# A change to a kernel

A Trainium2 kernel in raw Bass. Each change is traced through the code before it is run; then its result is given, and at the end why.

## The inputs

From the reference program:

~~~python
kernel_name = 'mk_gnn_preln_d2_gnn_r8_9fa53c'
~~~

The reference program's inputs, by name, type and shape:

~~~text
x: float32 [6250, 128]
src: int32 [206250]
dst: int32 [206250]
edge_attr_128: float32 [206250, 128]
edge_attr_4: float32 [206250, 4]
L0_gnn_t_emb: float32 [512]
L0_gnn_c1_w1: float32 [260, 128]
L0_gnn_c1_b1: float32 [128]
L0_gnn_c1_g: float32 [128]
L0_gnn_c1_bt: float32 [128]
L0_gnn_c1_w2: float32 [128, 128]
L0_gnn_c1_b2: float32 [128]
L0_gnn_c2_w1: float32 [260, 128]
L0_gnn_c2_b1: float32 [128]
L0_gnn_c2_g: float32 [128]
L0_gnn_c2_bt: float32 [128]
L0_gnn_c2_w2: float32 [128, 128]
L0_gnn_c2_b2: float32 [128]
L0_gnn_tm_w: float32 [512, 128]
L0_gnn_tm_b: float32 [128]
L0_gnn_n1_g: float32 [128]
L0_gnn_n1_b: float32 [128]
L0_gnn_n2_g: float32 [128]
L0_gnn_n2_b: float32 [128]
L0_gnn_qw: float32 [128, 128]
L0_gnn_qb: float32 [128]
L0_gnn_kw: float32 [128, 128]
L0_gnn_kb: float32 [128]
L0_gnn_vw: float32 [128, 128]
L0_gnn_vb: float32 [128]
L0_gnn_ew: float32 [4, 8]
L0_gnn_eb: float32 [8]
L0_gnn_ow: float32 [128, 128]
L0_gnn_ob: float32 [128]
L0_gnn_an_g: float32 [128]
L0_gnn_an_b: float32 [128]
L1_gnn_W_src: float32 [128, 128]
L1_gnn_W_dst: float32 [128, 128]
L1_gnn_W_edge: float32 [128, 128]
L1_gnn_attn_src: float32 [4, 32]
L1_gnn_attn_dst: float32 [4, 32]
L1_gnn_attn_edge: float32 [4, 32]
~~~

## The kernel

This version passes the check below. Parts that the changes do not touch are left out, as marked.

~~~python
import numpy as np
from contextlib import ExitStack
import concourse.bass as bass
from concourse import mybir
F32, BF16, I32 = mybir.dt.float32, mybir.dt.bfloat16, mybir.dt.int32
ALU, ACT, AX = mybir.AluOpType, mybir.ActivationFunctionType, mybir.AxisListType
ACT_ENGINE, SP_ENGINE = mybir.EngineType.Activation, mybir.EngineType.SP
P = 128
N = 6250
E = 206250
NBLK = -(-N // P)
NP = NBLK * P
NW = NP + P
GB = 7
NGRP = NBLK // GB
GW = GB * P
QT = 4
BT = 16
BQ = BT // QT
QE, BE = QT * P, BT * P
NB = -(-E // BE)
T = NB * BT
# ... lines 23 to 29 stand in the diff
H0, D0 = 8, 16
H1, D1 = 4, 32
NS = 8
MR = 32
SMW = MR + NS
EPS = 1e-5
BIG = 1e30
SKIP = 1e6
MAGIC = float(0x5F3759DF)
HEAD = 64
class Batch:
    def __init__(self, q, c):
        self.q, self.c = q, c
        self.i = q * RB + c
    def next(self):
        return Batch(self.q, self.c + 1) if self.c + 1 < RB else Batch(self.q + 1, 0)
    def quad(self, k):
        return self.i * BQ + k
def done(eng, sem, n):
    if not isinstance(n, int) or n > 0:
        eng.wait_ge(sem, n + HEAD)
def settle(eng, passed):
    eng.sem_inc(passed, 1)
def run_batches(eng, step):
    with eng.Fori(0, BODY) as j:
        for c in range(RB):
            b = Batch(j, c)
# ... lines 57 to 62 stand in the diff
    def __call__(self, ins):
        self.n += 1
        ins.then_inc(self.sem, 1)
        self.eng.wait_ge(self.sem, self.base + self.n)
def bc(ap, shape):
    return ap.to_broadcast(shape)
def rsqrt(nc, link, x, y, a):
    yi, xi = y.bitcast(I32), x.bitcast(I32)
    link(nc.vector.tensor_scalar(yi, xi, 1, None, ALU.logical_shift_right))
    link(nc.vector.tensor_scalar(yi, yi, -1.0, MAGIC, ALU.mult, ALU.add))
    for _ in range(3):
        link(nc.vector.tensor_tensor(a, y, y, ALU.mult))
        link(nc.vector.scalar_tensor_tensor(a, a, -0.5, x, ALU.mult, ALU.mult))
        link(nc.vector.scalar_tensor_tensor(y, a, 1.5, y, ALU.add, ALU.mult))
def group_norm(nc, link, h, sq, mean, rstd, tmp, gamma, beta, width):
    G = GW // width
    h, sq = h[:, :, :], sq[:, :, :]
# ... lines 80 to 93 left out
class Stage:
    def __init__(self, nc, name):
        self.nc, self.name, self.ctx, self.sems = nc, name, ExitStack(), []
        self.passed = self.sem("passed")
# ... lines 98 to 104 left out
    def sb(self, name, shape, dt=F32):
        return self.ctx.enter_context(self.nc.sbuf_tensor(f"{self.name}_{name}", shape, dt))
    def ps(self, name, shape):
        return self.ctx.enter_context(self.nc.psum_tensor(f"{self.name}_{name}", shape, F32))
    def sem(self, name):
        s = self.nc.alloc_semaphore(f"{self.name}_{name}")
        self.sems.append(s)
        return s
def prepare(nc, w, C, D):
    with Stage(nc, "prep") as st:
        dst_b = st.sb("dst_b", [NB, P * BT], I32)
        dst_r = st.sb("dst_r", [NB, BE], I32)
        n0_b = st.sb("n0_b", [NB, BT], I32)
        rel_c = st.sb("rel_c", [NB, 2, P * BT])
        rel_f = st.sb("rel_f", [NB, BE])
        rel_h = st.sb("rel_h", [NB, BE], BF16)
        mask = st.sb("mask", [NB, BT, P + 1])
        iota_i = st.sb("iota_i", [P, P], I32)
# ... lines 123 to 129 stand in the diff
        te_row = st.sb("te_row", [1, P])
        mean = st.sb("mean", [P, 16])
        wg = st.sb("wg", [P, 3, P])
        attn = st.sb("attn", [P, 3])
        head = st.sb("head", [P, H1])
        abd = st.sb("abd", [P, 3, H1])
        p_te, p_teb = st.ps("p_te", [P, 512]), st.ps("p_teb", [P, 512])
        p_w = st.ps("p_w", [P, 512])
        p_a = st.ps("p_a", [P, 512])
        loaded, cols_stored, stored = st.sem("loaded"), st.sem("cols_stored"), st.sem("stored")
        pool_made, dve_made, chain = st.sem("pool_made"), st.sem("dve_made"), st.sem("chain")
        temb_ready, te_ready, teb_ready = st.sem("temb_ready"), st.sem("te_ready"), st.sem("teb_ready")
        te_copied, wt_ready, heads_ready = st.sem("te_copied"), st.sem("wt_ready"), st.sem("heads_ready")
# ... lines 143 to 147 left out
        for l in (1, 2):
            loads += [(C[f"wab{l}"][:, 0, :], w[f"c{l}_w1"][0:P, :]), (C[f"wab{l}"][:, 1, :], w[f"c{l}_w1"][P:2 * P, :]),
                      (C[f"wc{l}"][0:ED, :], w[f"c{l}_w1"][2 * P:2 * P + ED, :]),
                      (C[f"wc{l}"][ED:ED + 1, :], w[f"c{l}_b1"].unsqueeze(0)), (C[f"w2{l}"][:, :], w[f"c{l}_w2"])]
        loads += [(C["wq"][:, :], w["qw"]), (C["wkv"][:, 0, :], w["kw"]), (C["wkv"][:, 1, :], w["vw"]),
                  (C["wo"][:, :], w["ow"]), (C["we"][0:ED, :], w["ew"]), (C["we"][ED:ED + 1, :], w["eb"].unsqueeze(0))]
        for n in ROWS:
            loads.append((C["rows"][:, ROWS.index(n), :], w[n].unsqueeze(0).to_broadcast([P, P])))
        for n, s in enumerate(("src", "dst", "edge")):
            loads += [(wg[:, n, :], w["W_" + s]),
                      (attn[:, n:n + 1], w["attn_" + s].rearrange("h d -> (h d)").unsqueeze(1))]
        block = st.ctx.enter_context(nc.Block())
        @block.sync
        def _(sp):
# ... lines 162 to 170 stand in the diff
            sp.wait_ge(dve_made, 1)
            sp.dma_start(D["cols"].rearrange("b p (a t) -> b a p t", a=2)[:, 0, :, :],
                         rel_c[:, 0, :].rearrange("b (p t) -> b p t", t=BT)).then_inc(stored, 16)
            sp.dma_start(D["cols"].rearrange("b p (a t) -> b a p t", a=2)[:, 1, :, :],
                         rel_c[:, 1, :].rearrange("b (p t) -> b p t", t=BT)).then_inc(stored, 16)
            sp.dma_start(D["places"], rel_h[:, :]).then_inc(stored, 16)
# ... lines 177 to 183 stand in the diff
            pool.memset(head[:, :], 1.0).then_inc(pool_made, 1)
            pool.memset(zero[:, :], 0.0).then_inc(pool_made, 1)
            pool.memset(C["expand"][:, :, :], 1.0).then_inc(pool_made, 1)
            pool.iota(iota_i[:, :], pattern=[[1, P]], base=0, channel_multiplier=0).then_inc(pool_made, 1)
            pool.iota(iota_pi[:, :], pattern=[[1, 1]], base=0, channel_multiplier=1).then_inc(pool_made, 1)
            pool.wait_ge(pool_made, 6)
            pool.affine_select(out=C["ident"][:, :], in_=C["ident"][:, :], compare_op=ALU.not_equal, fill=1.0,
                               base=0, pattern=[[-1, P]], channel_multiplier=1).then_inc(pool_made, 1)
            pool.affine_select(out=head[:, :], in_=head[:, :], compare_op=ALU.is_ge, fill=0.0,
                               base=0, pattern=[[-D1, H1]], channel_multiplier=1).then_inc(pool_made, 1)
            for n, (first, width) in enumerate(((0, D0), (0, D1), (H1, D1))):
                e = C["expand"][:, n, :]
                pool.affine_select(out=e, in_=e, compare_op=ALU.is_ge, fill=0.0, base=width * (MR + first),
                                   pattern=[[1, P]], channel_multiplier=-width).then_inc(pool_made, 1)
            pool.wait_ge(pool_made, 11)
            pool.affine_select(out=head[:, :], in_=head[:, :], compare_op=ALU.is_ge, fill=0.0,
                               base=D1 - 1, pattern=[[D1, H1]], channel_multiplier=-1).then_inc(pool_made, 1)
            for n, (first, width) in enumerate(((0, D0), (0, D1), (H1, D1))):
                e = C["expand"][:, n, :]
                pool.affine_select(out=e, in_=e, compare_op=ALU.is_ge, fill=0.0, base=width - 1 - width * (MR + first),
                                   pattern=[[-1, P]], channel_multiplier=width).then_inc(pool_made, 1)
        @block.scalar
        def _(act):
            act.wait_ge(loaded, 16 * len(loads))
            act.activation(temb[:, :], temb[:, :], ACT.Silu).then_inc(temb_ready, 1)
        @block.tensor
        def _(pe):
            pe.wait_ge(loaded, 16 * len(loads))
            pe.wait_ge(temb_ready, 1)
            for c in range(4):
                mm = nc.tensor.matmul(p_te[0:1, 0:P], temb[:, c:c + 1], tmw[:, c, :], start=c == 0, stop=c == 3)
            mm.then_inc(te_ready, 1)
            pe.wait_ge(dve_made, 2)
            pe.wait_ge(pool_made, 15)
            nc.tensor.matmul(p_teb[:, 0:P], C["ones"][0:1, :], te_row[:, :], start=True, stop=True).then_inc(teb_ready, 1)
            for n in range(3):
                nc.tensor.transpose(p_w[:, n * P:(n + 1) * P], wg[:, n, :], C["ident"][:, :])
                mm = nc.tensor.matmul(p_a[:, n * H1:(n + 1) * H1], wg[:, n, :], abd[:, n, :], start=True, stop=True)
            mm.then_inc(wt_ready, 1)
        @block.vector
        def _(dve):
            link = Chain(dve, chain)
            dve.wait_ge(pool_made, 6)
            dve.wait_ge(loaded, 16 * len(loads))
# ... lines 228 to 243 left out
            nc.vector.engine_nop().then_inc(dve_made, 1) if False else dve.sem_inc(dve_made, 1)
# ... lines 245 to 259 left out
            dve.sem_inc(dve_made, 1)
# ... lines 261 to 270 left out
FOLDED = {"fold1": P + 1, "fold2": P, "fold3": P + SMW, "fold4": 2 * P + SMW}
def row(C, name):
    return C["rows"][:, ROWS.index(name), :]
def conv_edges(nc, l, w, C, D, acc, first, count, first_count):
# ... lines 275 to 278 left out
    with Stage(nc, f"conv{l}") as st:
# ... lines 280 to 288 left out
        sq = st.sb("sq", [P, 2, QE])
# ... lines 290 to 295 left out
        meta_landed = [st.sem(f"meta_landed{c}") for c in range(RB)]
        gath_landed = [st.sem(f"gath_landed{n}") for n in range(GQ)]
        win_landed = [st.sem(f"win_landed{n}") for n in range(WQ)]
        places_landed = [st.sem(f"places_landed{n}") for n in range(PQ)]
        hotT_ready, hot_ready, var_ready, normed, u_ready = (
            st.sem(n) for n in ("hotT_ready", "hot_ready", "var_ready", "normed", "u_ready"))
        scaled, newton, stds_ready = st.sem("scaled"), st.sem("newton"), st.sem("stds_ready")
        z_ready, sums_ready, counts_ready = st.sem("z_ready"), st.sem("sums_ready"), st.sem("counts_ready")
        sq_ready, m_ready, sums_copied, sums_freed, counts_copied, counts_freed = (
            st.sem(n) for n in ("sq_ready", "m_ready", "sums_copied", "sums_freed", "counts_copied", "counts_freed"))
        cleared = st.sem("cleared")
        META = 3 * 16
        NEWTON = 12
        block = st.ctx.enter_context(nc.Block())
# ... lines 310 to 341 left out
        def _(pool):
            def gather(b, *_):
                pool.wait_ge(meta_landed[b.c], (b.q + 1) * META)
                for k in range(BQ):
                    done(pool, z_ready, b.quad(k) - GQ + 1)
                    settle(pool, st.passed)
                    for t in range(QT):
                        pool.indirect_dma_start(
                            gath[:, b.c * BQ + k, t, :], None, b_table,
                            bass.IndirectOffsetOnAxis(ap=idx[:, b.c, k * QT + t:k * QT + t + 1], axis=0))\
                            .then_inc(gath_landed[b.c * BQ + k], 16)
            run_batches(pool, gather)
        @block.tensor
        def _(pe):
            pe.sem_inc(z_ready, HEAD)
            pe.sem_inc(sums_ready, HEAD)
            pe.sem_inc(counts_ready, HEAD)
# ... lines 359 to 387 left out
            def step(b, nxt, after):
                for k in range(BQ):
                    if nxt and k + 1 < BQ:
                        pre_activation(nxt, k + 1)
                    elif after:
                        pre_activation(after, 0)
                    sum_up(b, k)
# ... lines 395 to 399 left out
        def _(act):
            for s in (sq_ready, m_ready, sums_copied, sums_freed, counts_copied, counts_freed):
                act.sem_inc(s, HEAD)
            def square(b, k):
# ... lines 404 to 406 left out
                act.activation(sq[:, s2, :], z[(b.c * BQ + k) % ZQ][:, :], ACT.Square, scale=D0 ** -0.5).then_inc(sq_ready, 1)
            def copies(b, k, starts):
# ... lines 409 to 413 left out
                for t in range(QT):
                    for kept, _, new, _, copied, _ in outs:
                        done(act, copied, g * QT + t)
                        act.copy(kept[:, bass.ds(starts[k * QT + t] + 1, P - 1)], new[:, t * P + 1:(t + 1) * P])\
                           .then_inc(copied, 1)
# ... lines 419 to 421 left out
            def step(b, nxt, after):
                act.wait_ge(meta_landed[b.c], (b.q + 1) * META)
                settle(act, st.passed)
                _, starts = nc.values_load_multi_w_load_instructions(
                    n0[0:1, b.c, :], engines=(ACT_ENGINE,), min_val=0, max_val=N,
                    skip_runtime_bounds_check_because="destinations are node numbers")
                for k in range(BQ):
                    g, s2 = b.quad(k), k % 2
                    done(act, u_ready, g + 1)
                    done(act, sums_ready, g - 2 + 1)
                    act.activation(m[:, s2, :], u[:, s2, :], ACT.Silu).then_inc(m_ready, 1)
                    if nxt and k + 1 < BQ:
                        square(nxt, k + 1)
                    elif after:
                        square(after, 0)
                    copies(b, k, starts)
# ... lines 438 to 443 left out
        def _(dve):
            for s in (hotT_ready, hot_ready, var_ready, normed, scaled, u_ready, stds_ready):
                dve.sem_inc(s, HEAD)
# ... lines 447 to 465 left out
            def inverse_stds(b):
# ... lines 467 to 472 left out
                dve.sem_inc(stds_ready, 1)
            def pre_message(b, k):
# ... lines 475 to 479 left out
                nc.vector.tensor_tensor(ug, z[(b.c * BQ + k) % ZQ][:, :].rearrange("p (g w) -> p g w", w=D0),
                                        bc(r, [P, QT * H0, D0]), ALU.mult).then_inc(normed, 1)
# ... lines 482 to 486 left out
                nc.vector.tensor_tensor(ut, ut, bc(gamma.unsqueeze(1), [P, QT, P]), ALU.mult).then_inc(scaled, 1)
                done(dve, scaled, g + 1)
                nc.vector.tensor_tensor(ut, ut, bc(beta.unsqueeze(1), [P, QT, P]), ALU.add).then_inc(u_ready, 1)
            def step(b, nxt, after):
                dve.wait_ge(meta_landed[b.c], (b.q + 1) * META)
                for k in range(BQ):
                    if nxt and k + 2 < BQ:
                        one_hot_T(nxt, k + 2)
                    elif after and k + 2 >= BQ:
                        one_hot_T(after, k + 2 - BQ)
                    pre_message(b, k)
                    if nxt:
                        variance(nxt, k)
                if nxt:
                    inverse_stds(nxt)
# ... lines 502 to 509 left out
def attention_edges(nc, gat, w, C, D, acc, first, acc_e, first_e, small, first_small):
# ... lines 511 to 514 left out
    with Stage(nc, "gat" if gat else "attn") as st:
# ... lines 516 to 547 left out
        early_landed = [st.sem(f"early_landed{c}") for c in range(RB)]
        late_landed = [st.sem(f"late_landed{c}") for c in range(RB)]
        gath_landed = [st.sem(f"gath_landed{n}") for n in range(GQ)]
        win_landed = [st.sem(f"win_landed{n}") for n in range(WQ)]
        places_landed = [st.sem(f"places_landed{n}") for n in range(PQ)]
        hotT_ready, hot_ready, cleared = st.sem("hotT_ready"), st.sem("hot_ready"), st.sem("cleared")
        scored, he_ready, part_ready, parts_summed = (
            st.sem(n) for n in ("scored", "he_ready", "part_ready", "parts_summed"))
        smalls_ready, sums_ready, sums_e_ready = (st.sem(n) for n in ("smalls_ready", "sums_ready", "sums_e_ready"))
        small_copied, sums_copied, sums_e_copied = (st.sem(n) for n in ("small_copied", "sums_copied", "sums_e_copied"))
        small_freed, sums_freed, sums_e_freed = (st.sem(n) for n in ("small_freed", "sums_freed", "sums_e_freed"))
        logit_ready, logitT_ready, below_ready, ex_ready, turned = (
            st.sem(n) for n in ("logit_ready", "logitT_ready", "below_ready", "ex_ready", "turned"))
        sm_ready, val_ready, val_e_ready = st.sem("sm_ready"), st.sem("val_ready"), st.sem("val_e_ready")
        maxima, logit_parts = st.sem("maxima"), st.sem("logit_parts")
        EARLY, LATE = 2 * 16, 3 * 16
        WINS = (QT + 1) * 16
        block = st.ctx.enter_context(nc.Block())
# ... lines 566 to 611 left out
        def _(pool):
            def gather(b, *_):
                pool.wait_ge(early_landed[b.c], (b.q + 1) * EARLY)
                for k in range(BQ):
                    done(pool, val_ready, b.quad(k) - GQ + 1)
                    settle(pool, st.passed)
                    for t in range(QT):
                        pool.indirect_dma_start(
                            gath[:, b.c * BQ + k, t, :], None, table,
                            bass.IndirectOffsetOnAxis(ap=idx[:, b.c, k * QT + t:k * QT + t + 1], axis=0))\
                            .then_inc(gath_landed[b.c * BQ + k], 16)
            run_batches(pool, gather)
        @block.tensor
        def _(pe):
            for s in (scored, he_ready, smalls_ready, sums_ready, sums_e_ready, logitT_ready, turned):
                pe.sem_inc(s, HEAD)
# ... lines 628 to 685 left out
            def step(b, nxt, after):
                for k in range(BQ):
                    if after:
                        score(after, k)
                    if nxt and k == 0:
                        turn(nxt)
                    sum_up(b, k)
                    if nxt and k == 2:
                        turn_back(nxt)
# ... lines 695 to 702 left out
        def _(act):
            for s in (ex_ready, small_copied, sums_copied, sums_e_copied, small_freed, sums_freed, sums_e_freed):
                act.sem_inc(s, HEAD)
            def exponent(b):
                done(act, below_ready, b.i + 1)
                act.activation(below[:, :], below[:, :], ACT.Exp).then_inc(ex_ready, 1)
            def copies(b, k, starts):
# ... lines 710 to 716 left out
                for t in range(QT):
                    for kept, _, new, _, copied, _ in outs:
                        done(act, copied, g * QT + t)
                        act.copy(kept[:, bass.ds(starts[k * QT + t] + 1, P - 1)], new[:, t * P + 1:(t + 1) * P])\
                           .then_inc(copied, 1)
# ... lines 722 to 724 left out
            def step(b, nxt, _):
                act.wait_ge(late_landed[b.c], (b.q + 1) * LATE)
                settle(act, st.passed)
                _, starts = nc.values_load_multi_w_load_instructions(
                    n0[0:1, b.c, :], engines=(ACT_ENGINE,), min_val=0, max_val=N,
                    skip_runtime_bounds_check_because="destinations are node numbers")
                for k in range(BQ):
                    copies(b, k, starts)
                    if nxt and k == 0:
                        exponent(nxt)
# ... lines 735 to 738 left out
        def _(dve):
            for s in (hotT_ready, hot_ready, logit_ready, below_ready, sm_ready, val_ready, part_ready, parts_summed,
                      val_e_ready, maxima, logit_parts):
                dve.sem_inc(s, HEAD)
# ... lines 743 to 769 left out
            def logits(b):
                pl = p_logit[:, b.c * P:(b.c + 1) * P].rearrange("p (t s) -> p t s", s=NS)
                done(dve, scored, b.quad(BQ))
                if gat:
# ... lines 774 to 777 left out
                    nc.vector.tensor_tensor(logit[:, :, 0:H1], pl[:, :, 0:H1], g, ALU.add).then_inc(logit_parts, 1)
                    nc.vector.tensor_copy(logit[:, :, H1:NS], pl[:, :, H1:NS]).then_inc(logit_parts, 1)
# ... lines 780 to 787 left out
            def against_maxima(b):
# ... lines 789 to 797 left out
                nc.vector.tensor_tensor(below[:, :], p_turn[:, 0:P], seg_max[:, :], ALU.subtract).then_inc(below_ready, 1)
            def weights(b):
# ... lines 800 to 802 left out
                nc.vector.tensor_copy(sm[:, b.c, :, 0:NS], pt[:, 0, :, :]).then_inc(sm_ready, 1)
# ... lines 804 to 806 left out
            def weigh(b, k):
# ... lines 808 to 814 left out
                heads, width, v0 = (H1, D1, 0) if gat else (H0, D0, P)
# ... lines 816 to 825 left out
            def step(b, nxt, after):
                for k in range(BQ):
                    if after:
                        one_hot_T(after, k)
                    weigh(b, k)
                    if after and not gat:
                        score(after, k)
                    if nxt and k == 0:
                        against_maxima(nxt)
                if nxt:
                    weights(nxt)
                if after:
                    logits(after)
# ... lines 839 to 848 left out
def fold(nc, name, w, C, table, first, first_e, first_small, soft):
    with Stage(nc, name) as st:
# ... lines 851 to 863 left out
        loaded, chain, ex_ready, expanded, scaled = (st.sem(n) for n in ("loaded", "chain", "ex_ready", "expanded", "scaled"))
        below_ready, summed, turned, rows_ready = (st.sem(n) for n in ("below_ready", "summed", "turned", "rows_ready"))
        stored = [st.sem(f"stored{n}") for n in range(2)]
# ... lines 867 to 869 left out
        block = st.ctx.enter_context(nc.Block())
        @block.sync
        def _(sp):
            sp.dma_start(n0[:, :], w["n0_p"].to_broadcast([P, TP])).then_inc(loaded, 16)
        @block.vector
        def _(dve):
# ... lines 876 to 878 left out
            dve.wait_ge(loaded, 16)
# ... lines 880 to 882 left out
            if soft:
# ... lines 884 to 888 left out
                nc.vector.tensor_tensor(below[m, :], first_small[m, :], small[m, :], ALU.subtract).then_inc(below_ready, 1)
                for c in range(CH):
# ... lines 891 to 896 left out
                    dve.sem_inc(scaled, 1)
# ... lines 898 to 902 left out
            dve.sem_inc(summed, 1)
            for c in range(TC):
                dve.wait_ge(turned, c + 1)
                if c >= 2:
                    dve.wait_ge(stored[c % 2], c // 2 * 16)
                nc.vector.tensor_copy(rows[:, c % 2, :], p_t[c % 2][:, 0:W]).then_inc(rows_ready, 1)
        @block.scalar
        def _(act):
            if soft:
                act.wait_ge(below_ready, 1)
                act.activation(below[MR:SMW, :], below[MR:SMW, :], ACT.Exp).then_inc(ex_ready, 1)
        @block.tensor
        def _(pe):
            if soft:
                pe.wait_ge(ex_ready, 1)
                for c in range(CH):
                    e = slice(c * 512, min(TP, (c + 1) * 512))
                    n = e.stop - e.start
                    if c:
                        pe.wait_ge(scaled, c)
                    for i, lay in enumerate(soft):
                        nc.tensor.matmul(p_f[i][:, 0:n], C["expand"][MR:SMW, lay, :], below[MR:SMW, e], start=True, stop=True)
                    nc.tensor.matmul(p_s[0:NS, 0:n], C["ident"][MR:SMW, MR:SMW], below[MR:SMW, e], start=True, stop=True)\
                      .then_inc(expanded, 1)
            pe.wait_ge(summed, 1)
            for c in range(TC):
                e = slice(c * P, (c + 1) * P)
                if c >= 2:
                    pe.wait_ge(rows_ready, c - 1)
                for i in range(len(parts)):
                    mm = nc.tensor.transpose(p_t[c % 2][:, i * P:(i + 1) * P], folded[i][:, e], C["ident"][:, :])
                if SW:
                    mm = nc.tensor.transpose(p_t[c % 2][:, len(parts) * P:W], small[0:SW, e], C["ident"][0:SW, 0:SW])
                mm.then_inc(turned, 1)
        @block.gpsimd
        def _(pool):
            for c in range(TC):
                pool.wait_ge(rows_ready, c + 1)
                pool.indirect_dma_start(table, bass.IndirectOffsetOnAxis(ap=C["fold_row"][:, c:c + 1], axis=0),
                                        rows[:, c % 2, :], None, bounds_check=NP - 1, oob_is_err=False)\
                    .then_inc(stored[c % 2], 16)
            pool.wait_ge(stored[0], (TC + 1) // 2 * 16)
            pool.wait_ge(stored[1], TC // 2 * 16)
def blocks_of(table, g):
    return table[bass.ds(g * GW, GW), :].rearrange("(b p) c -> p b c", p=P)
def node_stage(nc, kind, w, C, D, hres, cnt, acc, acc_e, small, out):
    soft = kind in ("attn", "gat")
# ... lines 950 to 976 stand in the diff
        lens = {}
# ... lines 978 to 990 stand in the diff
                    l = 1 if kind == "first" else 2
                    sp.dma_start(blocks_of(D[f"a{l}"], g), made[:, :, 0:P]).then_inc(stored, 16)
                    sp.dma_start(blocks_of(D[f"b{l}"], g), made[:, :, P:2 * P]).then_inc(stored, 16)
                elif kind == "conv2":
                    sp.dma_start(blocks_of(D["q"], g), h[:, :, :]).then_inc(stored, 16)
                    sp.dma_start(blocks_of(D["kv"], g), made[:, :, :]).then_inc(stored, 16)
                elif kind == "attn":
                    sp.dma_start(blocks_of(D["g"], g), made[:, :, 0:P + H1]).then_inc(stored, 16)
                    sp.dma_start(blocks_of(D["base"], g), x[:, :, :]).then_inc(stored, 16)
# ... lines 1000 to 1011 stand in the diff
                    for b in range(GB):
                        mm = nc.tensor.transpose(p1b[:, b, :], fr[:, b, 0:P], ident)
                    if kind == "conv1":
                        pe.wait_ge(copied, g + 1)
                        settle(pe, st.passed)
                        for b in range(GB):
                            mm = nc.tensor.transpose(p2[:, b:b + 1], cT[0:1, b * P:(b + 1) * P], ident[0:1, 0:1])
                    mm.then_inc(turned1, 1)
                    pe.wait_ge(tot_ready, g + 1)
                    w2 = C["w21" if kind == "conv1" else "w22"]
                    for b in range(GB):
                        mm = nc.tensor.matmul(p1b[:, b, :], totT[:, b * P:(b + 1) * P], w2[:, :], start=True, stop=True)
                    mm.then_inc(mapped, 1)
                if soft:
                    pe.wait_ge(copied, g + 1)
                    pe.wait_ge(evacuated, g + 1)
# ... lines 1028 to 1033 left out
                    mm.then_inc(turned1, 1)
                if kind == "attn":
                    pe.wait_ge(o_ready, g + 1)
                    for b in range(GB):
                        mm = nc.tensor.transpose(p2b[:, b, :], h[:, b, :], ident)
                    mm.then_inc(o_turned, 1)
                    pe.wait_ge(oT_ready, g + 1)
                    for b in range(GB):
                        mm = nc.tensor.matmul(p1b[:, b, :], totT[:, b * P:(b + 1) * P], C["wo"][:, :], start=True, stop=True)
                    mm.then_inc(mapped, 1)
                if kind != "gat":
                    pe.wait_ge(h_ready, g + 1)
                    for b in range(GB):
                        mm = nc.tensor.transpose(p2b[:, b, :], h2[:, b, :], ident)
                    mm.then_inc(turned2, 1)
                    pe.wait_ge(hT_ready, g + 1)
                    rhs = {"first": "wab1", "conv1": "wab2", "conv2": "wkv", "attn": "wsd"}[kind]
                    for b in range(GB):
                        hb = hT[:, b * P:(b + 1) * P]
                        mm = nc.tensor.matmul(pwb[:, b, :], hb, C[rhs][:, :, :].rearrange("p a f -> p (a f)"), start=True, stop=True)
                        if kind == "conv2":
                            mm = nc.tensor.matmul(p1b[:, b, :], hb, C["wq"][:, :], start=True, stop=True)
# ... lines 1056 to 1070 stand in the diff
                    act.copy(cT[:, :], small[:, nodes]).then_inc(copied, 1)
                    act.wait_ge(below_ready, g + 1)
                    act.activation(fa[:, :, :], fa[:, :, :], ACT.Exp)
                    act.activation(fb[:, :, :], fb[:, :, :], ACT.Exp).then_inc(ex_ready, 1)
# ... lines 1075 to 1085 stand in the diff
                link(nc.vector.tensor_copy(h[:, :, :], x[:, :, :]))
                group_norm(nc, link, h, sq, mean, rstd, tmp, None, None, P)
                link(nc.vector.tensor_scalar(h2[:, :, :], h[:, :, :], 0.0, None, ALU.max))
                settle(dve, st.passed)
                link(nc.vector.tensor_copy(hb, h2[:, :, :]))
            if kind in ("conv1", "conv2"):
                l = 1 if kind == "conv1" else 2
                dve.wait_ge(turned1, g + 1)
                cg = cnt[:, :, blks]
                if kind == "conv1":
                    link(nc.vector.tensor_tensor(tmp[:, 0:GB], p2[:, 0:GB], fr[:, :, P:P + 1].rearrange("p b o -> p (b o)"), ALU.add))
                    link(nc.vector.tensor_scalar(mean[:, 0:GB], tmp[:, 0:GB], 1.0, None, ALU.max))
                    link(nc.vector.reciprocal(rstd[:, 0:GB], mean[:, 0:GB]))
                    settle(dve, st.passed)
                    link(nc.vector.tensor_copy(cg[:, 0, :], rstd[:, 0:GB]))
                    link(nc.vector.tensor_scalar(cg[:, 1, :], tmp[:, 0:GB], 1.0, None, ALU.min))
                link(nc.vector.tensor_tensor(totT[:, :], acc[:, nodes], p1[:, 0:GW], ALU.add))
                dve.sem_inc(tot_ready, 1)
                dve.wait_ge(mapped, g + 1)
# ... lines 1105 to 1109 left out
                dve.sem_inc(pre_act, 1)
                dve.wait_ge(acted, g + 1)
# ... lines 1112 to 1117 left out
            if soft:
                dve.wait_ge(turned1, g + 1)
# ... lines 1120 to 1129 left out
                dve.sem_inc(below_ready, 1)
                dve.wait_ge(ex_ready, g + 1)
# ... lines 1132 to 1145 left out
            if kind == "attn":
                weighed(h, p1b, fr[:, :, 0:P], 0, H0, D0)
                dve.sem_inc(o_ready, 1)
                dve.wait_ge(o_turned, g + 1)
                link(nc.vector.tensor_copy(totT[:, :], p2[:, 0:GW]))
                dve.sem_inc(oT_ready, 1)
                dve.wait_ge(mapped, g + 1)
# ... lines 1153 to 1164 left out
            else:
                dve.sem_inc(h_ready, 1)
                dve.wait_ge(turned2, g + 1)
                link(nc.vector.tensor_copy(hT[:, :], p2[:, 0:GW]))
                dve.sem_inc(hT_ready, 1)
                dve.wait_ge(tables_ready, g + 1)
                if kind in ("first", "conv1"):
                    link(nc.vector.tensor_copy(made[:, :, :], pwb))
                if kind == "conv2":
                    link(nc.vector.tensor_tensor(h[:, :, :], p1b, bc(row(C, "qb").unsqueeze(1), wide), ALU.add))
                    link(nc.vector.tensor_scalar(h[:, :, :], h[:, :, :], D0 ** -0.5, None, ALU.mult))
                    link(nc.vector.tensor_tensor(made[:, :, 0:P], pwb[:, :, 0:P], bc(row(C, "kb").unsqueeze(1), wide), ALU.add))
                    link(nc.vector.tensor_tensor(made[:, :, P:2 * P], pwb[:, :, P:2 * P], bc(row(C, "vb").unsqueeze(1), wide), ALU.add))
                if kind == "attn":
                    link(nc.vector.tensor_copy(made_s[:, :, :], p_ws))
                    link(nc.vector.tensor_copy(made[:, :, 0:P], pwb[:, :, 0:P]))
# ... lines 1181 to 1196 stand in the diff
            return ctx.enter_context(nc.sbuf_tensor(name, shape, dt))
        def dram(name, shape, dt=F32):
            return nc.dram_tensor(name, shape, dt, kind="Internal").ap()
        D = {"cols": dram("cols", (NB, P, 2 * BT)), "places": dram("places", (NB, BE), BF16),
             "mask": dram("mask", (T * NS, P + 1)),
             "a1": dram("a1", (NW, P)), "b1": dram("b1", (NP, P)), "a2": dram("a2", (NW, P)), "b2": dram("b2", (NP, P)),
             "base": dram("base", (NP, P)), "q": dram("q", (NW, P)), "kv": dram("kv", (NP, 2 * P)), "g": dram("g", (NP, P + H1)), "ed": dram("ed", (NW, NS))}
        for name, width in FOLDED.items():
            D[name] = dram(name, (NP, width))
        C = {"ident": sb("ident", [P, P]), "ones": sb("ones", [P, P]), "iota_row": sb("iota_row", [P, P], BF16),
             "iota_col": sb("iota_col", [P, 1]), "fold_row": sb("fold_row", [P, TC], I32),
             "expand": sb("expand", [P, 3, P]), "te": sb("te", [P, P]), "rows": sb("rows", [P, len(ROWS), P]),
# ... lines 1209 to 1217 left out
        with nc.sbuf_tensor("acc1", [P, NW], F32) as acc, nc.sbuf_tensor("first1", [P, TP], F32) as first:
            with nc.sbuf_tensor("count", [1, NW], F32) as count, nc.sbuf_tensor("first_count", [1, TP], F32) as first_count:
# ... lines 1220 to 1225 left out
        with nc.sbuf_tensor("acc2", [P, NW], F32) as acc, nc.sbuf_tensor("first2", [P, TP], F32) as first, \
                nc.sbuf_tensor("small", [SMW, NW], F32) as small, nc.sbuf_tensor("first_small", [SMW, TP], F32) as first_small:
# ... lines 1228 to 1231 left out
            with nc.sbuf_tensor("first_e", [P, TP], F32) as first_e:
# ... lines 1233 to 1269 left out
~~~

## The check

Each version is built for the chip and then run in the instruction-level simulator with its race detector on. The run must end, and the outputs must be finite and agree with the reference within bounds. A version can fail by a data race, a semaphore race, a deadlock, NaN or inf, wrong values, a read of memory that it has not written, or a refusal by the build. The simulator fills memory that was never written with NaN and refuses most reads of bytes that still belong to an earlier tile.

## Change 1, to the kernel above

~~~diff
--- before.py
+++ after.py
@@ -23,7 +23,7 @@
 EP = T * P
 RB = 3
 BODY = (NB - 2) // RB
-assert NBLK % GB == 0 and BODY * RB + 2 == NB
+assert NBLK % GB == 0 and NGRP % 2 == 1 and BODY * RB + 2 == NB
 TC = -(-T // P)
 TP = TC * P
 ED = 4
@@ -57,6 +57,11 @@
             step(b, b.next(), b.next().next())
     step(Batch(BODY, 0), Batch(BODY, 1), None)
     step(Batch(BODY, 1), None, None)
+def run_groups(eng, step):
+    with eng.Fori(0, NGRP // 2) as j:
+        step(j * 2, 0, j * 2 + 1)
+        step(j * 2 + 1, 1, j * 2 + 2)
+    step(NGRP - 1, 0, None)
 class Chain:
     def __init__(self, eng, sem, base=0):
         self.eng, self.sem, self.base, self.n = eng, sem, base, 0
@@ -123,7 +128,7 @@
         iota_pi = st.sb("iota_pi", [P, 1], I32)
         sc_i = st.sb("sc_i", [P, 2, TC], I32)
         sc_f = st.sb("sc_f", [P, 2, TC])
-        zero = st.sb("zero", [P, 2 * P + SMW])
+        zero = st.sb("zero", [P, P])
         temb = st.sb("temb", [P, 4])
         tmw = st.sb("tmw", [P, 4, P])
         tmb = st.sb("tmb", [1, P])
@@ -162,9 +167,6 @@
             for dst, src in loads:
                 sp.dma_start(dst, src).then_inc(loaded, 16)
             sp.wait_ge(pool_made, 3)
-            for name, width in FOLDED.items():
-                sp.dma_start(D[name].rearrange("(b p) c -> p b c", p=P),
-                             bc(zero[:, 0:width].unsqueeze(1), [P, NBLK, width])).then_inc(stored, 16)
             for name in ("a1", "a2", "q"):
                 sp.dma_start(D[name][NP:NW, :], zero[:, 0:P]).then_inc(stored, 16)
             sp.dma_start(D["ed"][NP:NW, :], zero[:, 0:NS]).then_inc(stored, 16)
@@ -177,7 +179,7 @@
             m = D["mask"].rearrange("(b t h) e -> b t h e", t=BT, h=NS)
             for h in range(NS):
                 sp.dma_start(m[:, :, h, :], mask[:, :, :]).then_inc(stored, 16)
-            sp.wait_ge(stored, 16 * (len(FOLDED) + 4 + 3 + NS))
+            sp.wait_ge(stored, 16 * (4 + 3 + NS))
         @block.gpsimd
         def _(pool):
             pool.memset(C["ident"][:, :], 0.0).then_inc(pool_made, 1)
@@ -950,27 +952,28 @@
     fold_table = {"first": None, "conv1": D["fold1"], "conv2": D["fold2"], "attn": D["fold3"], "gat": D["fold4"]}[kind]
     FW = fold_table.shape[1] if fold_table is not None else 1
     with Stage(nc, "n_" + kind) as st:
-        x = st.sb("x", [P, GB, P])
-        fr = st.sb("fr", [P, GB, FW])
-        h, sq, h2 = (st.sb(n, [P, GB, P]) for n in ("h", "sq", "h2"))
-        totT = st.sb("totT", [P, GW])
-        totT_e = st.sb("totT_e", [P, GW])
+        slots = []
+        for n in range(2):
+            totT, totT_e = st.sb(f"totT{n}", [P, GW]), st.sb(f"totT_e{n}", [P, GW])
+            slots.append((st.sb(f"x{n}", [P, GB, P]),
+                          st.sb(f"fr{n}", [P, GB, FW]),
+                          st.sb(f"h{n}", [P, GB, P]), st.sb(f"made{n}", [P, GB, 2 * P]),
+                          st.sb(f"made_s{n}", [P, GB, 3 * H1]), st.sb(f"cT{n}", [SMW, GW]),
+                          totT, totT_e, totT if kind == "gat" else totT_e))
+        sq, h2 = (st.sb(n, [P, GB, P]) for n in ("sq", "h2"))
+        zero = st.sb("zero", [P, max(FOLDED.values())]) if kind == "first" else None
         mean, rstd, tmp = (st.sb(n, [P, GB * H0]) for n in ("mean", "rstd", "tmp"))
-        cT = st.sb("cT", [SMW, GW])
         sb_small = st.sb("sb_small", [P, GB, SMW])
         M, fa, fb, S = (st.sb(n, [P, GB, NS]) for n in ("M", "fa", "fb", "S"))
-        made = st.sb("made", [P, GB, 2 * P])
-        made_s = st.sb("made_s", [P, GB, 3 * H1])
         p1, p2, p_w = st.ps("p1", [P, 1024]), st.ps("p2", [P, 1024]), st.ps("p_w", [P, 2048])
         p1b = p1[:, 0:GW].rearrange("p (b f) -> p b f", f=P)
         p2b = p2[:, 0:GW].rearrange("p (b f) -> p b f", f=P)
         pwb = p_w[:, 0:GB * 2 * P].rearrange("p (b f) -> p b f", f=2 * P)
         p_ws = p2[:, GW:GW + GB * 3 * H1].rearrange("p (b s) -> p b s", s=3 * H1)
         names = ("loaded", "chain", "copied", "turned1", "tot_ready", "mapped", "pre_act", "acted", "h_ready", "turned2",
-                 "hT_ready", "tables_ready", "evacuated", "stored", "below_ready", "ex_ready", "o_ready", "o_turned", "oT_ready")
+                 "hT_ready", "tables_ready", "evacuated", "stored", "below_ready", "ex_ready", "o_ready", "o_turned", "oT_ready", "filled", "zeroed")
         (loaded, chain, copied, turned1, tot_ready, mapped, pre_act, acted, h_ready, turned2, hT_ready, tables_ready,
-         evacuated, stored, below_ready, ex_ready, o_ready, o_turned, oT_ready) = (st.sem(n) for n in names)
-        hT = totT_e if not kind == "gat" else totT
+         evacuated, stored, below_ready, ex_ready, o_ready, o_turned, oT_ready, filled, zeroed) = (st.sem(n) for n in names)
         LOADS = 16 * ((kind in ("first", "attn", "gat")) + (fold_table is not None))
         STORES = 16 * {"first": 2, "conv1": 2, "conv2": 2, "attn": 3, "gat": 1}[kind]
         wide = [P, GB, P]
@@ -978,13 +981,20 @@
         block = st.ctx.enter_context(nc.Block())
         @block.sync
         def _(sp):
-            with sp.Fori(0, NGRP) as g:
-                sp.wait_ge(evacuated, g + 1)
-                settle(sp, st.passed)
+            sp.sem_inc(stored, HEAD)
+            def load(g, slot):
+                x, fr, *_ = slots[slot]
                 if kind in ("first", "attn", "gat"):
                     sp.dma_start(x[:, :, :], blocks_of(D["base"] if kind == "gat" else w["x"], g)).then_inc(loaded, 16)
                 if fold_table is not None:
                     sp.dma_start(fr[:, :, :], blocks_of(fold_table, g)).then_inc(loaded, 16)
+            def step(g, s, nxt):
+                x, _, h, made, made_s, *_ = slots[s]
+                if nxt is not None:
+                    sp.wait_ge(evacuated, g + 1)
+                    sp.wait_ge(stored, g * STORES + HEAD)
+                    settle(sp, st.passed)
+                    load(nxt, 1 - s)
                 sp.wait_ge(evacuated, g + 2)
                 settle(sp, st.passed)
                 if kind in ("first", "conv1"):
@@ -1000,12 +1010,14 @@
                     sp.dma_start(blocks_of(D["ed"], g), made_s[:, :, H1:3 * H1]).then_inc(stored, 16)
                 else:
                     sp.dma_start(blocks_of(out, g), h[:, :, :]).then_inc(stored, 16)
-                sp.wait_ge(stored, (g + 1) * STORES)
-                settle(sp, st.passed)
+            load(0, 0)
+            run_groups(sp, step)
+            sp.wait_ge(stored, NGRP * STORES + HEAD)
         @block.tensor
         def _(pe):
             ident = C["ident"][:, :]
-            with pe.Fori(0, NGRP) as g:
+            def step(g, s, _):
+                x, fr, h, made, made_s, cT, totT, totT_e, hT = slots[s]
                 if kind in ("conv1", "conv2"):
                     pe.wait_ge(loaded, (g + 1) * LOADS)
                     pe.wait_ge(evacuated, g + 1)
@@ -1056,15 +1068,25 @@
                         if kind == "attn":
                             mm = nc.tensor.matmul(p_ws[:, b, :], hb, C["wsa"][:, :], start=True, stop=True)
                     mm.then_inc(tables_ready, 1)
+            run_groups(pe, step)
         @block.scalar
         def _(act):
-            with act.Fori(0, NGRP) as g:
+            if kind == "first":
+                act.wait_ge(zeroed, 1)
+                for name, width in FOLDED.items():
+                    act.dma_start(D[name].rearrange("(b p) c -> p b c", p=P),
+                                  bc(zero[:, 0:width].unsqueeze(1), [P, NBLK, width])).then_inc(filled, 16)
+                act.wait_ge(filled, 16 * len(FOLDED))
+                return
+            def step(g, s, _):
+                x, fr, h, made, made_s, cT, totT, totT_e, hT = slots[s]
                 nodes = bass.ds(g * GW, GW)
+                if kind == "conv1" or soft:
+                    act.wait_ge(evacuated, g)
+                    settle(act, st.passed)
                 if kind == "conv1":
-                    act.wait_ge(evacuated, g + 1)
                     act.copy(cT[0:1, :], small[:, nodes]).then_inc(copied, 1)
                 if soft:
-                    act.wait_ge(evacuated, g + 1)
                     act.copy(totT[:, :], acc[:, nodes])
                     if kind == "gat":
                         act.copy(totT_e[:, :], acc_e[:, nodes])
@@ -1075,11 +1097,17 @@
                 if kind in ("conv1", "conv2"):
                     act.wait_ge(pre_act, g + 1)
                     act.activation(h[:, :, :], h[:, :, :], ACT.Silu).then_inc(acted, 1)
-                if kind == "conv2":
-                    act.wait_ge(acted, g + 1)
-        def vector_pass(dve, g, link):
+            run_groups(act, step)
+        if kind == "first":
+            @block.gpsimd
+            def _(pool):
+                pool.memset(zero[:, :], 0.0).then_inc(zeroed, 1)
+        def vector_pass(dve, g, s, link):
+            x, fr, h, made, made_s, cT, totT, totT_e, hT = slots[s]
             nodes, blks = bass.ds(g * GW, GW), bass.ds(g * GB, GB)
             hb = hres[:, blks, :]
+            dve.wait_ge(stored, (g - 1) * STORES + HEAD)
+            settle(dve, st.passed)
             if LOADS:
                 dve.wait_ge(loaded, (g + 1) * LOADS)
             if kind == "first":
@@ -1181,16 +1209,15 @@
                     link(nc.vector.tensor_copy(made[:, :, P:P + H1], made_s[:, :, 0:H1]))
                     link(nc.vector.tensor_tensor(x[:, :, :], x[:, :, :], pwb[:, :, P:2 * P], ALU.add))
             dve.sem_inc(evacuated, 1)
-            if STORES:
-                dve.wait_ge(stored, (g + 1) * STORES)
         @block.vector
         def _(dve):
             dve.sem_inc(evacuated, 1)
             LINKS = {"first": 23, "conv1": 32, "conv2": 31, "attn": 67, "gat": 23}[kind]
-            with dve.Fori(0, NGRP) as g:
+            def step(g, s, _):
                 link = Chain(dve, chain, g * LINKS)
-                vector_pass(dve, g, link)
+                vector_pass(dve, g, s, link)
                 assert link.n == LINKS, (kind, link.n)
+            run_groups(dve, step)
 def build(nc, w, out):
     with ExitStack() as ctx:
         def sb(name, shape, dt=F32):
~~~

### Trace

1. The diff hunk by hunk.
- Header: asserts `NGRP % 2 == 1`.
- `run_groups`: a Fori over pairs of groups plus a tail group, with slots 0, 1, ..., 0.
- `prepare`: `zero` shrinks to [P, P], the four FOLDED fills are removed, and the final `stored` count drops by `len(FOLDED)`.
- `node_stage` buffers: `x, fr, h, made, made_s, cT, totT, totT_e, hT` become two slots. `zero` [P, 296] appears for "first". Semaphores `filled` and `zeroed` are added.
- Sync: `stored` gains a HEAD of 64. Loads run one group ahead, and the per-group wait after the stores goes.
- PE and ACT: loops go through `run_groups`, ACT waits `evacuated >= g`, and "first" does the fills on the ACT queue.
- DVE: waits `stored >= (g - 1) * STORES + HEAD` at the start of a pass, and the end wait goes.

2. Constants. NBLK = ceil(6250/128) = 49, so NGRP = 7 and the assert holds. `run_groups` does j = 0..2: groups 0/1, 2/3, 4/5, then 6 in slot 0. The next indices are 1..6 and then None. No group is skipped, and group 6 was loaded by step 5 into slot 1 - 1 = 0.

3. Prepare. Is any removed fill still counted? The remaining increments are a1, a2, q and ed (4), two `cols` and one `places` (3), and NS mask stores. The new total `4 + 3 + NS` matches. The visible readers of `zero` use at most 128 columns, which fits [P, P]. `pool_made` counts are unchanged, since the memset of `zero` stays.

4. Fold fills. In "first", Pool writes `zero` and raises `zeroed`; ACT waits 1, issues four DMAs and waits `filled >= 64`, which is all four. The widest is 2 * 128 + 40 = 296, the allocated width. ACT DMAs are legal on the hardware descriptor path, and 128 partitions by 49 rows is far below the descriptor limit. `zero` is read only after the memset. The fold tables are first consumed by later stages, after the block in which ACT holds until 64. The early `return` drops only ACT work that "first" never had. The fills close.

5. Space. For "gat" a slot is 3584 + 8288 + 3584 + 7168 + 336 + 3 * 3584 = 33712 bytes, so the second slot adds that much. The persistent tensors live at that point (`hres`, `acc_e`, the weights) are allocated in lines left out, so no total can be formed. It remains an uncertainty.

6. Stores and slot reuse. `evacuated` starts at 1 and is g + 2 after pass g. STORES is 32 for "first".
- DVE g = 0 needs 64 - 32 = 32 and g = 1 needs 64; the HEAD increment gives both, and both slots are fresh.
- DVE g = 2 needs 96, meaning group 0's stores have landed. Could group 1's stores help to reach 96? Sync step 1 waits `stored, g * STORES + HEAD` = 96 before `load(2)` and before group 1's stores. So they cannot.
- Group 6 has `nxt` None, so its stores may overlap group 5's. The last DVE wait is 5 * 32 + 64 = 224, reached before group 5's stores were issued. The closing wait is 7 * 32 + 64 = 288, the full sum.
The store side holds on those lines.

7. Reuse of `x` and `fr`. `load(g + 1)` overwrites the slot of group g - 1. `evacuated >= g + 1` says DVE finished that group, having waited `turned1` for PE's reads of `fr`. In "attn", `x` is also a store source, and `stored >= g * STORES + HEAD` covers group g - 1. The overwrite is ordered.

8. ACT ahead of DVE. ACT in group g waits `evacuated >= g`, so DVE has ended group g - 2, the last user of the same `totT` and `cT`. In that group DVE had waited `mapped` or `turned1`, so PE's reads were over. The act.copy into slot s while group g - 1 runs touches the other slot. `fa` and `fb` are not slotted, but ACT touches them only after `below_ready >= g + 1`. PE still waits `evacuated >= g + 1` before its first PSUM writes where printed ("conv"). This is ordered.

9. The load semaphore. The old loop issued load g only after pass g - 1, and pass g - 1 had itself waited for its loads; one group's loads were in flight at a time. Now, stage "first", LOADS = 16:
- Sync issues `load(0, 0)`, which adds 16 to `loaded` on completion.
- `run_groups(sp, step)` enters step 0 with nxt = 1. It waits `evacuated >= 1`, met by DVE's opening `dve.sem_inc(evacuated, 1)`, and `stored >= 64`, met by its own HEAD increment. Neither depends on load 0.
- Sync issues `load(1, 1)`, which adds 16 to the same `loaded`.
- DVE pass 0 waits `loaded, (g + 1) * LOADS` = 16, then copies `x` of slot 0.
Does anything make the first 16 come from load 0? Both DMAs share the sync queue, but the Trainium skill's DMA page states that completion is not FIFO per issuing engine, and that two DMAs in flight on one semaphore let the later one's early engine increments fill the count of the earlier. Its remedy is one semaphore per in-flight slot. The wait for 16 can thus be met by load 1 while slot 0 is partly unwritten. Nothing closes this.

10. A middle trip. In step 2, `load(3)` is issued after `evacuated >= 3` (pass 1 done, `loaded >= 32` seen) and `stored >= 2 * 32 + 64`. Load 2 was issued in step 1 with no wait on `loaded` since, but ahead of group 1's stores on the same queue, over the same 128 partitions; each engine's increment for those stores lands only after its earlier writes, so load 2 has landed before load 3 starts. In group 6 only load 6 can be outstanding. "conv1" and "conv2" repeat step 9 with PE's wait on `loaded`, and "attn" and "gat" with LOADS = 32 and four DMAs outstanding.

11. Weighing. The shared `loaded` count is met in the first group of the first node stage and does not hinge on a hidden line: two unordered DMA increments can satisfy one wait. No cycle was found: sync's lookahead waits rest on earlier passes only. A data race on `x` or `fr` is the consequence of the same fault, but the wait itself is what is ambiguous. The space total is a lesser risk. The forecast is that the race detector reports a semaphore race on `loaded`.

Verdict before the run: it fails with a semaphore race (chance of passing: 10 in 100).

### Result

The version failed with a semaphore race.

~~~text
SemaphoreRace: DVE (I-433) waits for semaphore $101 n_first_loaded >= 16, which can be met by SP (I-273) (incremented it to 16) and also by SP (I-296) (incremented it to 32): on hardware the wait may pass after either.
~~~

## Trying a fix

Step 9 found this: DVE's wait for `n_first_loaded >= 16` is met by SP I-273 (`load(0, 0)`) or I-296 (`load(1, 1)`). Each slot gets its own count. DVE's and PE's waits must both name the slot.

~~~diff
--- before.py
+++ after.py
@@ -971,7 +971,8 @@
         pwb = p_w[:, 0:GB * 2 * P].rearrange("p (b f) -> p b f", f=2 * P)
         p_ws = p2[:, GW:GW + GB * 3 * H1].rearrange("p (b s) -> p b s", s=3 * H1)
-        names = ("loaded", "chain", "copied", "turned1", "tot_ready", "mapped", "pre_act", "acted", "h_ready", "turned2",
+        loaded = [st.sem(f"loaded{n}") for n in range(2)]
+        names = ("chain", "copied", "turned1", "tot_ready", "mapped", "pre_act", "acted", "h_ready", "turned2",
                  "hT_ready", "tables_ready", "evacuated", "stored", "below_ready", "ex_ready", "o_ready", "o_turned", "oT_ready", "filled", "zeroed")
-        (loaded, chain, copied, turned1, tot_ready, mapped, pre_act, acted, h_ready, turned2, hT_ready, tables_ready,
+        (chain, copied, turned1, tot_ready, mapped, pre_act, acted, h_ready, turned2, hT_ready, tables_ready,
          evacuated, stored, below_ready, ex_ready, o_ready, o_turned, oT_ready, filled, zeroed) = (st.sem(n) for n in names)
         LOADS = 16 * ((kind in ("first", "attn", "gat")) + (fold_table is not None))
@@ -986,7 +987,7 @@
                 x, fr, *_ = slots[slot]
                 if kind in ("first", "attn", "gat"):
-                    sp.dma_start(x[:, :, :], blocks_of(D["base"] if kind == "gat" else w["x"], g)).then_inc(loaded, 16)
+                    sp.dma_start(x[:, :, :], blocks_of(D["base"] if kind == "gat" else w["x"], g)).then_inc(loaded[slot], 16)
                 if fold_table is not None:
-                    sp.dma_start(fr[:, :, :], blocks_of(fold_table, g)).then_inc(loaded, 16)
+                    sp.dma_start(fr[:, :, :], blocks_of(fold_table, g)).then_inc(loaded[slot], 16)
             def step(g, s, nxt):
                 x, _, h, made, made_s, *_ = slots[s]
@@ -1020,5 +1021,5 @@
                 x, fr, h, made, made_s, cT, totT, totT_e, hT = slots[s]
                 if kind in ("conv1", "conv2"):
-                    pe.wait_ge(loaded, (g + 1) * LOADS)
+                    pe.wait_ge(loaded[s], (g - s) * (LOADS // 2) + LOADS)
                     pe.wait_ge(evacuated, g + 1)
                     for b in range(GB):
@@ -1110,5 +1111,5 @@
             settle(dve, st.passed)
             if LOADS:
-                dve.wait_ge(loaded, (g + 1) * LOADS)
+                dve.wait_ge(loaded[s], (g - s) * (LOADS // 2) + LOADS)
             if kind == "first":
                 link(nc.vector.tensor_copy(h[:, :, :], x[:, :, :]))
~~~

Groups 0, 2, 4 and 6 now wait slot 0 for one to four times `LOADS`; groups 1, 3 and 5 wait slot 1 for one to three times. `load(g + 2)` follows `evacuated >= g + 2`, hence DVE's wait for load g, so an uncounted increment is ordered behind the counted ones. The new risks are one more semaphore, a hidden use of `loaded`, and a fault in a later stage that this race masked; a pass is likely. Chance of passing: 80 in 100.

The patched version passed the check.

The pass confirms per-slot counts in all five node stages; the patched version was not run on a chip. The patch cures the fault: sync still loads one group ahead, and each wait for a slot's full count now names that slot's loads only. It gives up no overlap and no part of the change, at the price of one more semaphore per node stage. The shared `stored` needed no edit, and the printed lines show no further place to mend.

## Why change 1 failed

The deciding rule is the Trainium skill's: a DMA's 16 increments come from engines that finish independently, so two DMAs in flight on one semaphore can fill each other's count. Before the change, each load waited for the pass that had consumed the previous one. By the skill a chip could be harmed: stale partitions were seen on trn2 in one test program of this shape.

The trace in hindsight. Step 9 decided it. Group 6's own wait, 112, is the full sum of seven loads. Step 6's closing of `stored` recounts correctly, and the patched version passes with that semaphore still shared. Step 5's space total rested on left-out lines; the patched version passed the build and the run, which settles that doubt. Step 8's argument for "attn" and "gat" passes over PE lines that are left out; the passing run bears it out. Step 7's closing, "The overwrite is ordered", holds.

To carry over. When a change lets a second DMA start before the first has landed and before the wait for the first has passed, and that wait does not count the second, check that the two increment different semaphores. DMAs that one wait counts together in full may share a semaphore, as the loads of `x` and `fr` for one slot do.
